# A change to a kernel

A Trainium2 kernel in raw Bass. Each change is traced through the code before it is run; then its result is given, and at the end why.

## The inputs

From the reference program:

~~~python
kernel_name = 'mk_adj_preln_d1_adj_r2_53883b'
_drawn_inputs = setup_inputs
def setup_inputs(seed: int=0):
    np.random.seed(seed)
    _w = jnp.asarray
    def _rec_inputs():
        import jax
        import jax.numpy as jnp
        _gk = jax.random.key(seed)
        x = 8.953e-05 + 1 * jax.random.normal(jax.random.fold_in(_gk, 1), (5000, 64), jnp.float32)
        _w = (1.0 + jnp.arange(5000, dtype=jnp.float32)) ** (-0.5)
        _w = _w / _w.mean()
        _pij = jnp.clip(0.0032 * _w[:, None] * _w[None, :], 0.0, 1.0)
        _a = jax.random.uniform(jax.random.fold_in(_gk, 2), (5000, 5000)) < _pij
        _a = jnp.logical_or(_a, jnp.eye(5000, dtype=bool))
        _af = _a.astype(jnp.float32)
        _af = _af * jax.random.uniform(jax.random.fold_in(_gk, 3), (5000, 5000), jnp.float32, 0.05, 1)
        adj = _af
        return (x, adj)
    x, adj = _rec_inputs()
    def _L0_gnn_setup():
        import jax, jax.numpy as jnp
        import numpy as np
        N = 5000
        F = 64
        H = 64
        EPS = 1e-07
        key = jax.random.key(seed)
        k1, k2, k3, k4, k5 = jax.random.split(key, 5)
        x = jax.random.normal(k1, (N, F), dtype=jnp.float32)
        adj_matrix = jax.random.uniform(k2, (N, N), dtype=jnp.float32)
        num_neighbors = jax.random.uniform(k3, (N,), dtype=jnp.float32)
        fc_w = jax.random.normal(k4, (H, 2 * F), dtype=jnp.float32) / np.sqrt(2 * F)
        fc_b = jax.random.normal(k5, (H,), dtype=jnp.float32) * 0.01
        return {'x': x, 'adj_matrix': adj_matrix, 'num_neighbors': num_neighbors, 'fc_w': fc_w, 'fc_b': fc_b}
    _L0_gnn_all = _L0_gnn_setup()
    _L0_gnn_in = {k: v for k, v in _L0_gnn_all.items() if k in ('num_neighbors', 'fc_w', 'fc_b')}
    del _L0_gnn_all
    return {'x': x, 'adj': adj, 'L0_gnn_num_neighbors': _L0_gnn_in['num_neighbors'], 'L0_gnn_fc_w': _L0_gnn_in['fc_w'], 'L0_gnn_fc_b': _L0_gnn_in['fc_b']}
def setup_inputs(seed=0):
    import zlib
    import numpy as np
    out = dict(_drawn_inputs(seed))
    spreads = {}
    factors = {}
    for name, (base, spread) in spreads.items():
        noise = np.random.default_rng([zlib.crc32(name.encode()), seed]).standard_normal(out[name].shape)
        drawn = base * np.exp(spread * noise) if base else spread * noise
        out[name] = jnp.asarray(drawn.astype(out[name].dtype))
    for name, factor in factors.items():
        out[name] = (out[name] * factor).astype(out[name].dtype)
    return out
~~~

## The kernel

This version passes the check below.

~~~python
from contextlib import ExitStack
import numpy as np
import concourse.bass as bass
from concourse import mybir
ALU = mybir.AluOpType
ACT = mybir.ActivationFunctionType
F32 = mybir.dt.float32
F32R = mybir.dt.float32r
AX_X = mybir.AxisListType.X
P = 128
BANK = 512
BANK_TILES = BANK // P
RAW = 6
PLAIN = 2
SPLITS = RAW - 1
EXTRA = PLAIN
HALVES = 3
PEEL = (8, 20, 8)
LAST = 1
ROUND = 8
LN_EPS = 1e-5
DIV_EPS = 1e-7
def gnn_layer(nc, x, adj_t, num_neighbors, fc_t, fc_b, out):
    N, F = x.shape
    CH = N // P
    REM = N - CH * P
    TILES = CH + 1
    assert 0 < REM <= 32 and TILES % ROUND == 0 and all((CH - k - LAST) % RAW == 0 for k in PEEL) and 2 * F == P
    GROUPS = [(0, 16, 0), (16, 16, 4), (32, 8, 2)]
    G = len(GROUPS)
    assert sum(g[1] for g in GROUPS) == TILES
    WIDE = GROUPS[0][1] * P
    ROUNDS = TILES // ROUND
    REM_AT = 7
    SUMS_AT = HALVES - 1
    TRANSPOSE_AT = {1 + 3 * r: r for r in range(ROUNDS)}
    HT_AT = {c + HALVES: r for c, r in TRANSPOSE_AT.items()}
    SELF_AT = {c + 2: r for c, r in TRANSPOSE_AT.items()}
    SELF_OUT_AT = {c + HALVES: r for c, r in SELF_AT.items()}
    NEIGHBOR_AT = [{}, {6: 0, 12: 1}, {2: 2, 4: 3}]
    FINISH_AT = [{c + HALVES: r for c, r in k.items()} for k in NEIGHBOR_AT]
    def cols(g):
        t0, tiles, _ = GROUPS[g]
        return t0 * P, min(N, (t0 + tiles) * P) - t0 * P
    def banks(g):
        w = cols(g)[1]
        return [(GROUPS[g][2] + b, b * BANK, min(BANK, w - b * BANK)) for b in range(-(-w // BANK))]
    def plain(n, s):
        return s == PLAIN or (isinstance(n, int) and n < EXTRA)
    def split_index(q, s):
        return q * SPLITS + s - (s > PLAIN) - EXTRA
    def half_slot(s):
        return (s - (s > PLAIN)) % HALVES
    def half_slot_free(n, s):
        last = [s - d for d in range(1, RAW + 1) if (s - d) % RAW != PLAIN and half_slot((s - d) % RAW) == half_slot(s)][0]
        return n + (last - s) + 1
    with ExitStack() as ctx:
        def sb(name, shape, dt=F32):
            return ctx.enter_context(nc.sbuf_tensor(name, shape, dt))
        def sem(name):
            return ctx.enter_context(nc.semaphore(name))
        raw = [sb(f"raw{s}", [P, WIDE]) for s in range(RAW)]
        hi = [sb(f"hi{s}", [P, WIDE], F32R) for s in range(HALVES)]
        lo = [sb(f"lo{s}", [P, WIDE], F32R) for s in range(HALVES)]
        adj_rem = sb("adj_rem", [REM, WIDE])
        x_sb = sb("x_sb", [P, TILES, F])
        h_sb = sb("h_sb", [P, TILES, F])
        square = sb("square", [P, TILES, F])
        self_sb = sb("self_sb", [P, TILES, F])
        h_parts = sb("h_parts", [P, TILES, 2, F], F32R)
        w_split = [sb(f"w_split{s}", [P, 2 * F], F32R) for s in range(RAW)]
        w_plain = [sb(f"w_plain{s}", [P, 2 * F]) for s in range(PLAIN + 1)]
        w_rem = sb("w_rem", [REM, 2 * F])
        ht = [sb(f"ht{i}", [F + 1, ROUND * P]) for i in range(2)]
        sums = sb("sums", [P, WIDE])
        prod = sb("prod", [P, ROUND * F])
        w_self = sb("w_self", [F + 1, F])
        w_nbr = sb("w_nbr", [2 * F, F])
        nn = sb("nn", [P, TILES])
        rnn = sb("rnn", [P, TILES])
        ident = sb("ident", [P, P])
        mean = sb("mean", [P, TILES])
        var = sb("var", [P, TILES])
        std = sb("std", [P, TILES])
        rstd = sb("rstd", [P, TILES])
        psum = [ctx.enter_context(nc.psum_tensor(f"bank{b}", [P, BANK], F32)) for b in range(8)]
        T_BANKS, S_BANK, Y_BANK = (2, 3), 0, [1, 1, 0, 1, 0]
        x_cleared = sem("x_cleared")
        x_loaded = [sem("x_loaded_first"), sem("x_loaded_rest")]
        nn_cleared = sem("nn_cleared")
        nn_loaded = sem("nn_loaded")
        weights_loaded = sem("weights_loaded")
        raw_loaded = [sem(f"raw_loaded{s}") for s in range(RAW)]
        rem_loaded = sem("rem_loaded")
        ln_dve = sem("ln_dve")
        ln_act = sem("ln_act")
        ident_cleared = sem("ident_cleared")
        ident_ready = sem("ident_ready")
        ones_ready = sem("ones_ready")
        h_hi_done = sem("h_hi_done")
        h_lo_done = sem("h_lo_done")
        plain_cleared = sem("plain_cleared")
        rem_ready = sem("rem_ready")
        staged = sem("staged")
        hi_done = sem("hi_done")
        lo_done = sem("lo_done")
        pe_done = sem("pe_done")
        rem_done = sem("rem_done")
        ht_transposed = sem("ht_transposed")
        ht_copied = sem("ht_copied")
        self_summed = sem("self_summed")
        self_copied = sem("self_copied")
        sums_copied = sem("sums_copied")
        y_ready = sem("y_ready")
        combine = sem("combine")
        out_ready = sem("out_ready")
        stored = sem("stored")
        rnn_chain = sem("rnn_chain")
        table_loaded = sem("table_loaded")
        LN_OPS = 8
        PARTS = [(0, ROUND), (ROUND, TILES)]
        x_main = x[0:CH * P, :].rearrange("(p t) f -> p t f", t=CH)
        nn_main = num_neighbors[0:CH * P].rearrange("(p t) -> p t", t=CH)
        nn_rem = num_neighbors[CH * P:N].rearrange("(p t) -> p t", t=1)
        out_main = out[0:CH * P, :].rearrange("(p t) f -> p t f", t=CH)
        bias_row = fc_b.rearrange("(a f) -> a f", a=1)
        def bcast(v):
            return v.unsqueeze(2).to_broadcast([P, v.shape[1], F])
        def steps(eng, g, step, between=None):
            def written_out(c):
                n = g * CH + c
                step(c, n, n // RAW, n % RAW)
            for c in range(PEEL[g]):
                written_out(c)
                if between is not None:
                    between(c)
            with eng.Fori(0, (CH - PEEL[g] - LAST) // RAW) as it:
                for j in range(RAW):
                    c0 = PEEL[g] + j
                    n0 = g * CH + c0
                    step(it * RAW + c0, it * RAW + n0, it + n0 // RAW, n0 % RAW)
            for c in range(CH - LAST, CH):
                written_out(c)
        def started(n, back):
            return not isinstance(n, int) or n >= back
        block = ctx.enter_context(nc.Block())
        @block.sync
        def _(sp):
            def load(g):
                c0, w = cols(g)
                def step(c, n, q, s):
                    if started(n, RAW):
                        if not plain(n - RAW, s):
                            sp.wait_ge(lo_done, split_index(q - 1, s) + 1)
                        else:
                            sp.wait_ge(pe_done, n - RAW + 1)
                    k0 = c * P
                    sp.dma_start(raw[s][:, 0:w], adj_t[bass.ds(k0, P), c0:c0 + w]).then_inc(raw_loaded[s], 16)
                return step
            def load_rem(g):
                c0, w = cols(g)
                if g:
                    sp.wait_ge(rem_done, g)
                sp.dma_start(adj_rem[:, 0:w], adj_t[CH * P:N, c0:c0 + w]).then_inc(rem_loaded, 16)
            def store(t0, t1):
                n_rows = min(t1, CH) - t0
                sp.dma_start(out_main[:, t0:t0 + n_rows, :], self_sb[:, t0:t0 + n_rows, :]).then_inc(stored, 16)
            sp.dma_start(x_sb[:, 0:ROUND, :], x_main[:, 0:ROUND, :]).then_inc(x_loaded[0], 16)
            sp.dma_start(x_sb[:, ROUND:CH, :], x_main[:, ROUND:CH, :]).then_inc(x_loaded[1], 16)
            sp.wait_ge(x_cleared, 1)
            sp.dma_start(x_sb[0:REM, CH, :], x[CH * P:N, :]).then_inc(x_loaded[1], 16)
            def between(g):
                def other(c):
                    if c == REM_AT - 2:
                        load_rem(g)
                    if g == 0 and c == RAW - 1:
                        load_small()
                return other
            def load_small():
                sp.wait_ge(table_loaded, 1)
                sp.dma_start(nn[:, 0:CH], nn_main).then_inc(nn_loaded, 16)
                sp.dma_start(nn[0:REM, CH:TILES], nn_rem).then_inc(nn_loaded, 16)
                sp.dma_start(w_self[0:F, :], fc_t[0:F, :]).then_inc(weights_loaded, 16)
                sp.dma_start(w_self[F:F + 1, :], bias_row).then_inc(weights_loaded, 16)
                sp.dma_start(w_nbr[0:F, :], fc_t[F:2 * F, :]).then_inc(weights_loaded, 16)
                sp.dma_start(w_nbr[F:2 * F, :], fc_t[F:2 * F, :]).then_inc(weights_loaded, 16)
            for g in range(G):
                steps(sp, g, load(g), between(g))
                if g:
                    t0, tiles, _ = GROUPS[g - 1]
                    sp.wait_ge(out_ready, (t0 + tiles) // ROUND)
                    store(t0, t0 + tiles)
            t0, tiles, _ = GROUPS[G - 1]
            sp.wait_ge(out_ready, TILES // ROUND)
            store(t0, t0 + tiles)
            sp.dma_start(out[CH * P:N, :], self_sb[0:REM, CH, :]).then_inc(stored, 16)
            sp.wait_ge(stored, 16 * (G + 1))
        @block.gpsimd
        def _(pool):
            nc.gpsimd.memset(ident[:], 0.0).then_inc(ident_cleared, 1)
            pool.wait_ge(ident_cleared, 1)
            nc.gpsimd.affine_select(out=ident[:], in_=ident[:], compare_op=ALU.not_equal, fill=1.0, base=0,
                                    pattern=[[-1, P]], channel_multiplier=1).then_inc(ident_ready, 1)
            pool.wait_ge(plain_cleared, PLAIN + 2)
            pool.wait_ge(h_hi_done, 1)
            pool.wait_ge(h_lo_done, 1)
            def step(c, n, q, s):
                if started(n, RAW):
                    pool.wait_ge(pe_done, n - RAW + 1)
                if not plain(n, s):
                    nc.gpsimd.tensor_copy(w_split[s][:].rearrange("p (a b f) -> p a b f", a=1, b=2),
                                          h_parts[:, bass.ds(c, 1), :, :]).then_inc(staged, 1)
                else:
                    nc.gpsimd.tensor_copy(w_plain[s][:, 0:F].rearrange("p (a f) -> p a f", a=1),
                                          h_sb[:, bass.ds(c, 1), :]).then_inc(staged, 1)
            def rest_of_h(c):
                if c == ROUND - 1:
                    pool.wait_ge(h_hi_done, 2)
                    pool.wait_ge(h_lo_done, 2)
                    nc.gpsimd.tensor_copy(w_rem[:, 0:F], h_sb[0:REM, CH, :]).then_inc(rem_ready, 1)
            for g in range(G):
                steps(pool, g, step, rest_of_h if g == 0 else None)
        @block.scalar
        def _(act):
            act.wait_ge(nn_cleared, 1)
            nc.scalar.activation(std[:, 0:1], nn[:, 0:1], ACT.Sqrt).then_inc(table_loaded, 1)
            def high(g):
                w = cols(g)[1]
                def step(c, n, q, s):
                    if plain(n, s):
                        return
                    act.wait_ge(raw_loaded[s], 16 * q + 16)
                    free = half_slot_free(n, s)
                    if not isinstance(free, int) or free > 0:
                        act.wait_ge(pe_done, free)
                    nc.scalar.activation(hi[half_slot(s)][:, 0:w], raw[s][:, 0:w], ACT.Copy).then_inc(hi_done, 1)
                return step
            def ln_square(part):
                t0, t1 = PARTS[part]
                act.wait_ge(ln_dve, LN_OPS * part + 3)
                nc.scalar.activation(square[:, t0:t1, :], h_sb[:, t0:t1, :], ACT.Square).then_inc(ln_act, 1)
            def ln_std(part):
                t0, t1 = PARTS[part]
                act.wait_ge(ln_dve, LN_OPS * part + 5)
                nc.scalar.activation(std[:, t0:t1], var[:, t0:t1], ACT.Sqrt).then_inc(ln_act, 1)
            def split_h(part):
                t0, t1 = PARTS[part]
                act.wait_ge(ln_dve, LN_OPS * (part + 1))
                nc.scalar.activation(h_parts[:, t0:t1, 0, :], h_sb[:, t0:t1, :], ACT.Copy).then_inc(h_hi_done, 1)
            def copy_ht(r):
                for i, b in enumerate(T_BANKS):
                    act.wait_ge(ht_transposed, 2 * r + i + 1)
                    if r >= 2 and i == 0:
                        act.wait_ge(self_summed, r - 1)
                    nc.scalar.activation(ht[r % 2][0:F, i * BANK:(i + 1) * BANK], psum[b][0:F, :],
                                         ACT.Copy).then_inc(ht_copied, 1)
            def copy_sums(g):
                act.wait_ge(pe_done, CH * (g + 1))
                if g:
                    act.wait_ge(y_ready, (GROUPS[g - 1][0] + GROUPS[g - 1][1]) // ROUND)
                for b, c0, w in banks(g):
                    nc.scalar.activation(sums[:, c0:c0 + w], psum[b][:, 0:w], ACT.Copy).then_inc(sums_copied, 1)
            ln_square(0)
            ln_std(0)
            split_h(0)
            ln_square(1)
            for g in range(G):
                def between(c, g=g):
                    if g == 0 and c in (3, 4):
                        (ln_std, split_h)[c - 3](1)
                    if g and c == SUMS_AT:
                        copy_sums(g - 1)
                    if g == 1 and c in HT_AT:
                        copy_ht(HT_AT[c])
                steps(act, g, high(g), between)
            copy_sums(G - 1)
        @block.vector
        def _(dve):
            nc.vector.memset(x_sb[:, CH, :], 0.0).then_inc(x_cleared, 1)
            nc.vector.memset(nn[:], 1.0).then_inc(nn_cleared, 1)
            for i in range(2):
                nc.vector.memset(ht[i][F:F + 1, :], 1.0).then_inc(ones_ready, 1)
            for w in (*w_plain, w_rem):
                nc.vector.memset(w[:], 0.0).then_inc(plain_cleared, 1)
            def low(g):
                w = cols(g)[1]
                def step(c, n, q, s):
                    if plain(n, s):
                        return
                    dve.wait_ge(hi_done, split_index(q, s) + 1)
                    i = half_slot(s)
                    nc.vector.tensor_tensor(lo[i][:, 0:w], raw[s][:, 0:w], hi[i][:, 0:w].bitcast(F32),
                                            ALU.subtract).then_inc(lo_done, 1)
                return step
            def invert_neighbors():
                dve.wait_ge(nn_loaded, 32)
                nc.vector.tensor_scalar(nn[:], nn[:], DIV_EPS, None, ALU.add).then_inc(rnn_chain, 1)
                dve.wait_ge(rnn_chain, 1)
                nc.vector.reciprocal(rnn[:], nn[:]).then_inc(rnn_chain, 1)
            def center(part):
                t0, t1 = PARTS[part]
                if part:
                    dve.wait_ge(x_loaded[1], 32)
                else:
                    dve.wait_ge(x_loaded[0], 16)
                nc.vector.tensor_reduce(mean[:, t0:t1], x_sb[:, t0:t1, :], AX_X, ALU.add).then_inc(ln_dve, 1)
                dve.wait_ge(ln_dve, LN_OPS * part + 1)
                nc.vector.tensor_scalar(mean[:, t0:t1], mean[:, t0:t1], 1.0 / F, None, ALU.mult).then_inc(ln_dve, 1)
                dve.wait_ge(ln_dve, LN_OPS * part + 2)
                nc.vector.tensor_tensor(h_sb[:, t0:t1, :], x_sb[:, t0:t1, :], bcast(mean[:, t0:t1]),
                                        ALU.subtract).then_inc(ln_dve, 1)
            def variance(part):
                t0, t1 = PARTS[part]
                dve.wait_ge(ln_act, 2 * part + 1)
                nc.vector.tensor_reduce(var[:, t0:t1], square[:, t0:t1, :], AX_X, ALU.add).then_inc(ln_dve, 1)
                dve.wait_ge(ln_dve, LN_OPS * part + 4)
                nc.vector.tensor_scalar(var[:, t0:t1], var[:, t0:t1], 1.0 / F, LN_EPS, ALU.mult,
                                        ALU.add).then_inc(ln_dve, 1)
            def normalize(part):
                t0, t1 = PARTS[part]
                dve.wait_ge(ln_act, 2 * part + 2)
                nc.vector.reciprocal(rstd[:, t0:t1], std[:, t0:t1]).then_inc(ln_dve, 1)
                dve.wait_ge(ln_dve, LN_OPS * part + 6)
                nc.vector.tensor_tensor(h_sb[:, t0:t1, :], h_sb[:, t0:t1, :], bcast(rstd[:, t0:t1]),
                                        ALU.mult).then_inc(ln_dve, 1)
                dve.wait_ge(ln_dve, LN_OPS * part + 7)
                nc.vector.tensor_scalar(h_sb[:, t0:t1, :], h_sb[:, t0:t1, :], 0.0, None, ALU.max).then_inc(ln_dve, 1)
            def low_h(part):
                t0, t1 = PARTS[part]
                dve.wait_ge(h_hi_done, part + 1)
                nc.vector.tensor_tensor(h_parts[:, t0:t1, 1, :], h_sb[:, t0:t1, :],
                                        h_parts[:, t0:t1, 0, :].bitcast(F32), ALU.subtract).then_inc(h_lo_done, 1)
            def copy_self(r):
                dve.wait_ge(self_summed, r + 1)
                nc.vector.tensor_copy(self_sb[:, r * ROUND:(r + 1) * ROUND, :],
                                      psum[S_BANK][:].rearrange("p (t f) -> p t f", f=F)).then_inc(self_copied, 1)
            def finish(r):
                t = slice(r * ROUND, (r + 1) * ROUND)
                p3 = prod[:].rearrange("p (t f) -> p t f", f=F)
                dve.wait_ge(y_ready, r + 1)
                if r == 0:
                    dve.wait_ge(rnn_chain, 2)
                nc.vector.tensor_tensor(p3, psum[Y_BANK[r]][:].rearrange("p (t f) -> p t f", f=F),
                                        bcast(rnn[:, t]), ALU.mult).then_inc(combine, 1)
                dve.wait_ge(combine, 2 * r + 1)
                dve.wait_ge(self_copied, r + 1)
                nc.vector.tensor_tensor(self_sb[:, t, :], p3, self_sb[:, t, :], ALU.add).then_inc(combine, 1)
                dve.wait_ge(combine, 2 * r + 2)
                nc.vector.scalar_tensor_tensor(self_sb[:, t, :], self_sb[:, t, :], 0.0, x_sb[:, t, :],
                                               ALU.max, ALU.add).then_inc(out_ready, 1)
            center(0)
            variance(0)
            normalize(0)
            low_h(0)
            center(1)
            variance(1)
            for g in range(G):
                def between(c, g=g):
                    if g == 0 and c in (3, 4):
                        (normalize, low_h)[c - 3](1)
                    if g == 0 and c == PEEL[g] - 1:
                        invert_neighbors()
                    if g == 1 and c in SELF_OUT_AT:
                        copy_self(SELF_OUT_AT[c])
                    if c in FINISH_AT[g]:
                        finish(FINISH_AT[g][c])
                steps(dve, g, low(g), between)
            finish(GROUPS[G - 1][0] // ROUND)
        @block.tensor
        def _(pe):
            def transpose_h(r):
                if r:
                    pe.wait_ge(ht_copied, 2 * r)
                else:
                    pe.wait_ge(sums_copied, len(banks(0)))
                for i in range(ROUND):
                    t = r * ROUND + i
                    b = T_BANKS[i // BANK_TILES]
                    last = nc.tensor.transpose(psum[b][0:F, (i % BANK_TILES) * P:(i % BANK_TILES + 1) * P],
                                               h_sb[:, t, :], ident[:])
                    if i % BANK_TILES == BANK_TILES - 1:
                        last.then_inc(ht_transposed, 1)
            def self_part(r):
                pe.wait_ge(ht_copied, 2 * (r + 1))
                if r:
                    pe.wait_ge(self_copied, r)
                for i in range(ROUND):
                    last = nc.tensor.matmul(psum[S_BANK][:, i * F:(i + 1) * F],
                                            ht[r % 2][:, i * P:(i + 1) * P], w_self[:], start=True, stop=True)
                last.then_inc(self_summed, 1)
            def neighbor_part(r, g):
                i0 = r * ROUND - GROUPS[g][0]
                before = sum(len(banks(k)) for k in range(g))
                pe.wait_ge(sums_copied, before + min(len(banks(g)), -(-(i0 + ROUND) // BANK_TILES)))
                users = [k for k in range(r) if Y_BANK[k] == Y_BANK[r]]
                if users:
                    pe.wait_ge(combine, 2 * users[-1] + 1)
                for i in range(ROUND):
                    last = nc.tensor.matmul(psum[Y_BANK[r]][:, i * F:(i + 1) * F],
                                            sums[:, (i0 + i) * P:(i0 + i + 1) * P], w_nbr[:], start=True, stop=True)
                last.then_inc(y_ready, 1)
            def remainder(g):
                pe.wait_ge(rem_ready, 1)
                pe.wait_ge(rem_loaded, 16 * (g + 1))
                for b, c0, w in banks(g):
                    last = nc.tensor.matmul(psum[b][:, 0:w], w_rem[:], adj_rem[:, c0:c0 + w], start=False, stop=False)
                last.then_inc(rem_done, 1)
            def multiply(g):
                def step(c, n, q, s):
                    first = isinstance(c, int) and c == 0
                    end = isinstance(c, int) and c == CH - 1
                    pe.wait_ge(staged, n + 1)
                    if not plain(n, s):
                        i = half_slot(s)
                        pe.wait_ge(hi_done, split_index(q, s) + 1)
                        for b, c0, w in banks(g):
                            nc.tensor.matmul(psum[b][:, 0:w], w_split[s][:], hi[i][:, c0:c0 + w],
                                             start=first, stop=False)
                        pe.wait_ge(lo_done, split_index(q, s) + 1)
                        for b, c0, w in banks(g):
                            last = nc.tensor.matmul(psum[b][:, 0:w], w_split[s][:], lo[i][:, c0:c0 + w],
                                                    start=False, stop=end)
                    else:
                        pe.wait_ge(raw_loaded[s], 16 * q + 16)
                        for b, c0, w in banks(g):
                            last = nc.tensor.matmul(psum[b][:, 0:w], w_plain[s][:], raw[s][:, c0:c0 + w],
                                                    start=first, stop=end)
                    last.then_inc(pe_done, 1)
                return step
            for g in range(G):
                if g == 2:
                    pe.wait_ge(ht_copied, 2 * (TILES // ROUND))
                def between(c, g=g):
                    if c == REM_AT:
                        remainder(g)
                    if g == 1 and c in SELF_AT:
                        self_part(SELF_AT[c])
                    if g == 1 and c in TRANSPOSE_AT:
                        transpose_h(TRANSPOSE_AT[c])
                    if c in NEIGHBOR_AT[g]:
                        neighbor_part(NEIGHBOR_AT[g][c], g - 1)
                steps(pe, g, multiply(g), between)
                if g == 0:
                    pe.wait_ge(ident_ready, 1)
                    pe.wait_ge(ones_ready, 2)
                    pe.wait_ge(weights_loaded, 64)
            neighbor_part(GROUPS[G - 1][0] // ROUND, G - 1)
def kernel(x, adj, L0_gnn_num_neighbors, L0_gnn_fc_w, L0_gnn_fc_b):
    import concourse.bacc as _bacc
    from concourse.bass_utils import run_bass_kernel_spmd as _run
    x = np.ascontiguousarray(x)
    n, f = x.shape
    whole = n // P * P
    order = np.concatenate([np.arange(whole).reshape(P, whole // P).T.ravel(), np.arange(whole, n)])
    arrays = {
        "x": x,
        "adj_t": np.ascontiguousarray(np.asarray(adj)[order][:, order].T),
        "num_neighbors": np.ascontiguousarray(L0_gnn_num_neighbors),
        "fc_t": np.ascontiguousarray(np.asarray(L0_gnn_fc_w).T),
        "fc_b": np.ascontiguousarray(L0_gnn_fc_b),
    }
    nc = _bacc.Bacc("TRN2", target_bir_lowering=False, num_devices=1)
    args = [nc.dram_tensor(k, v.shape, mybir.dt.from_np(v.dtype), kind="ExternalInput").ap() for k, v in arrays.items()]
    out = nc.dram_tensor("out", (n, f), F32, kind="ExternalOutput").ap()
    gnn_layer(nc, *args, out)
    r = _run(nc, [arrays], core_ids=[0])
    return r.results[0]["out"]
~~~

## The check

Each version is built for the chip and then run in the instruction-level simulator with its race detector on. The run must end, and the outputs must be finite and agree with the reference within bounds. A version can fail by a data race, a semaphore race, a deadlock, NaN or inf, wrong values, a read of memory that it has not written, or a refusal by the build. The simulator fills memory that was never written with NaN and refuses most reads of bytes that still belong to an earlier tile.

## Change 1, to the kernel above

~~~diff
--- before.py
+++ after.py
@@ -10,12 +10,12 @@
 P = 128
 BANK = 512
 BANK_TILES = BANK // P
-RAW = 6
-PLAIN = 2
+RAW = 7
+PLAIN = 4
 SPLITS = RAW - 1
-EXTRA = PLAIN
+EXTRA = 3
 HALVES = 3
-PEEL = (8, 20, 8)
+PEEL = (10, 17, 10)
 LAST = 1
 ROUND = 8
 LN_EPS = 1e-5
@@ -33,11 +33,11 @@
     ROUNDS = TILES // ROUND
     REM_AT = 7
     SUMS_AT = HALVES - 1
-    TRANSPOSE_AT = {1 + 3 * r: r for r in range(ROUNDS)}
+    TRANSPOSE_AT = {1: 0, 4: 1, 7: 2, 9: 3, 11: 4}
     HT_AT = {c + HALVES: r for c, r in TRANSPOSE_AT.items()}
     SELF_AT = {c + 2: r for c, r in TRANSPOSE_AT.items()}
     SELF_OUT_AT = {c + HALVES: r for c, r in SELF_AT.items()}
-    NEIGHBOR_AT = [{}, {6: 0, 12: 1}, {2: 2, 4: 3}]
+    NEIGHBOR_AT = [{}, {5: 0, 8: 1}, {2: 2, 5: 3}]
     FINISH_AT = [{c + HALVES: r for c, r in k.items()} for k in NEIGHBOR_AT]
     def cols(g):
         t0, tiles, _ = GROUPS[g]
@@ -69,7 +69,7 @@
         self_sb = sb("self_sb", [P, TILES, F])
         h_parts = sb("h_parts", [P, TILES, 2, F], F32R)
         w_split = [sb(f"w_split{s}", [P, 2 * F], F32R) for s in range(RAW)]
-        w_plain = [sb(f"w_plain{s}", [P, 2 * F]) for s in range(PLAIN + 1)]
+        w_plain = {s: sb(f"w_plain{s}", [P, 2 * F]) for s in (*range(EXTRA), PLAIN)}
         w_rem = sb("w_rem", [REM, 2 * F])
         ht = [sb(f"ht{i}", [F + 1, ROUND * P]) for i in range(2)]
         sums = sb("sums", [P, WIDE])
@@ -201,7 +201,7 @@
             pool.wait_ge(ident_cleared, 1)
             nc.gpsimd.affine_select(out=ident[:], in_=ident[:], compare_op=ALU.not_equal, fill=1.0, base=0,
                                     pattern=[[-1, P]], channel_multiplier=1).then_inc(ident_ready, 1)
-            pool.wait_ge(plain_cleared, PLAIN + 2)
+            pool.wait_ge(plain_cleared, len(w_plain) + 1)
             pool.wait_ge(h_hi_done, 1)
             pool.wait_ge(h_lo_done, 1)
             def step(c, n, q, s):
@@ -266,8 +266,8 @@
             ln_square(1)
             for g in range(G):
                 def between(c, g=g):
-                    if g == 0 and c in (3, 4):
-                        (ln_std, split_h)[c - 3](1)
+                    if g == 0 and c in (3, 5):
+                        (ln_std, split_h)[c // 5](1)
                     if g and c == SUMS_AT:
                         copy_sums(g - 1)
                     if g == 1 and c in HT_AT:
@@ -280,7 +280,7 @@
             nc.vector.memset(nn[:], 1.0).then_inc(nn_cleared, 1)
             for i in range(2):
                 nc.vector.memset(ht[i][F:F + 1, :], 1.0).then_inc(ones_ready, 1)
-            for w in (*w_plain, w_rem):
+            for w in (*w_plain.values(), w_rem):
                 nc.vector.memset(w[:], 0.0).then_inc(plain_cleared, 1)
             def low(g):
                 w = cols(g)[1]
@@ -356,8 +356,8 @@
             variance(1)
             for g in range(G):
                 def between(c, g=g):
-                    if g == 0 and c in (3, 4):
-                        (normalize, low_h)[c - 3](1)
+                    if g == 0 and c in (3, 5):
+                        (normalize, low_h)[c // 5](1)
                     if g == 0 and c == PEEL[g] - 1:
                         invert_neighbors()
                     if g == 1 and c in SELF_OUT_AT:
~~~

### Trace

1. The diff, hunk by hunk.
- Constants: RAW 6 to 7, PLAIN 2 to 4, EXTRA now 3, PEEL (10, 17, 10). This touches every slot index, `raw`, `w_split`, the half slots and the loop bounds.
- TRANSPOSE_AT and NEIGHBOR_AT: new steps for banks 0 to 3, `ht`, `sums` and their semaphores.
- `w_plain`: a dict with keys 0, 1, 2, 4.
- Pool: waits for `len(w_plain) + 1` on `plain_cleared`.
- Scalar and vector: the second half of the part 1 layer norm moves from c=4 to c=5, and the memset loop runs over `w_plain.values()`.

2. Asserts and trip counts. N=5000 gives CH=39, REM=8, TILES=40. 39-10-1=28 and 39-17-1=21 are both multiples of 7. The loops make 4, 3 and 4 trips. They start at n=10 (s=3), n=56 (s=0) and n=88 (s=4). The assert holds.

3. Space per partition, in bytes: raw 57344, hi and lo 49152, adj_rem 8192, x/h/square/self 40960, h_parts 20480, w_split 3584, w_plain 2048, w_rem 512, ht 8192, sums 8192, prod 2048, w_self and w_nbr 512, six small ones 960, ident 512. The sum is 202688. The Trainium skill's SBUF page gives about 208 KiB usable, so it fits with about 10,100 to spare.

4. Does `split_index` count without gaps? It is 6q + s - (s>4) - 3. n=3 gives 0, n=5 gives 1, n=6 gives 2, n=7 gives 3, n=10 gives 6. The middle case n=56 (q=8, s=0) gives 45; n=55 (q=7, s=6) gives 42+6-1-3=44. It is contiguous, and n=4, 11, 18 are skipped as plain.

5. Half slots: s=0,1,2,3,5,6 map to 0,1,2,0,1,2. Six splits per period of 7 is a multiple of 3, so the rotation holds across the wrap. `half_slot_free`: s=0 finds d=4 (s=3), s=1 finds d=3 (s=5), s=2 d=3 (s=6), s=3 d=3 (s=0), s=5 d=4 (s=1), s=6 d=4 (s=2). Each waits for `pe_done` of the true last user. At n=3 the value is 1, which is tile 0, a plain one; harmless. `lo` follows, since its writer waits for `hi_done`.

6. Reuse of `raw`. For n=7, 8, 9 `plain(n - RAW, s)` is true because n-7 is 0, 1, 2, so the load waits for `pe_done` 1, 2, 3. From n=10 in the loop n is an expression, and n-7=3 is the first split tile there; waits are on `lo_done` 1. Is the peel long enough to keep 0 to 2 as ints? 10 = RAW + EXTRA, exactly enough. Slot 4 always waits for `pe_done`.

7. Weights. Pool at n=0, 1, 2 and at s=4 writes `w_plain[s]`; the keys 0, 1, 2, 4 cover it. The tensor engine uses the same `plain(n, s)`. Columns F to 2F come from memsets: four plus `w_rem` is 5 increments, and Pool waits for 5. The tensor engine sees this through `staged`. `w_split[0]` is first written at n=7, before its matmul, also behind `staged`.

8. Start and stop. n=0 is plain, `start=first`. n=39 has s=4, so group 1 starts with a plain tile: M=128 with zero columns above F, so all partitions of the bank are started. n=116 has s=4 and ends with `stop=end`. n=38 (s=3) and n=77 (s=0) end as splits. All closed by lines in `multiply`.

9. Part 1 of the layer norm. `c // 5` gives 0 for 3 and 1 for 5. ACT: high(3), ln_std(1) waits for `ln_dve` 13, from variance(1) before the loop. DVE: low(3), normalize(1) waits for `ln_act` 4. ACT at c=5: high(5) waits for `pe_done` 2, split_h(1) waits for `ln_dve` 16. DVE at c=5: low, then low_h on `h_hi_done` 2. Pool needs both at c=7, before `w_rem`; the tensor engine needs `rem_ready` at c=7. Nothing in c≤5 needs tile 7, so no cycle. Sync issues load_rem at c=5 and load_small at c=6.

10. Are all callbacks inside the peel of 17? HT_AT is {4,7,10,12,14}, SELF_AT {3,6,9,11,13}, SELF_OUT_AT {6,9,12,14,16}, FINISH {8,11}. The largest is 16. In group 2: 2, 5, 5, 8, all under 10.

11. Deadlock in group 1, tile by tile for the tensor engine.
- c=1: transpose 0 needs `sums_copied` 4. ACT reaches copy_sums after high(41), which needs `pe_done` 38, then 39. Met.
- c=3: self 0 needs `ht_copied` 2; ACT c=4, n=43 needs `pe_done` 41, with 43 reached.
- c=6: self 1 needs `ht_copied` 4 (ACT c=7, n=46 plain) and `self_copied` 1 (DVE c=6, after `self_summed` 1). Met.
- c=9: self 2 needs `ht_copied` 6: ACT c=10, n=49 needs 46; 49 reached. `self_copied` 2 comes at DVE c=9.
- c=11: self 3 needs `ht_copied` 8 and `self_copied` 3, both at c=12 on their engines. High of n=51 (s=2) needs `pe_done` 49; 51 reached. The load of n=51 needs only the split of 44. DVE's finish(1) at c=11 needs `y_ready` 2, from c=8. Met.
- c=13: self 4 needs `ht_copied` 10 (ACT c=14, n=53 plain, transpose 4 done at c=11) and `self_copied` 4 (DVE c=14). Met.

12. `ht` reuse: copy_ht(2), (3), (4) wait for `self_summed` 1, 2, 3, the last readers of that buffer. Banks 2 and 3: transpose r waits for `ht_copied` 2r, and group 2 waits for 10.

13. Bank 1 and bank 0. neighbor 0 at c=5 follows `sums_copied` 4. neighbor 1 at c=8 waits for `combine` 1, which DVE gives in finish(0) at c=8, with `self_copied` 1 from c=6 and `y_ready` 1 from c=5. neighbor 2 writes bank 0 at group 2, c=2: is copy_self(4) finished? It precedes low of n=56 and later in the DVE queue, and the tensor engine waits for `lo_done` of n=78 to 80. The Trainium skill states that the VectorE queue is strict FIFO, and that a held-off start follows the pipeline drain; this orders the read far ahead. neighbor 3 waits for `combine` 3, neighbor 4 for 5.

14. `sums` reuse: copy_sums(1) at group 2, c=2 waits for `y_ready` 2 and `pe_done` 78; neighbor 2 waits for `sums_copied` 6. copy_sums(2) waits for 4, given at c=5. The out_ready counts 2, 4, 5 are unchanged.

15. Weighing. No fault was found in indices, space, order or legality. The riskiest new access is the reload of slots 0 to 2 at n=7 to 9 against the plain matmuls, closed by `sp.wait_ge(pe_done, n - RAW + 1)` with the peel of 10; the tightest wait chain is self 3 at c=11, closed by `half_slot_free` giving 49. The forecast is that the version will pass.

Verdict before the run: it passes the check (chance of passing: 90 in 100).

### Result

The version passed the check.

## Why change 1 passed

A near version deadlocked:

~~~text
DeadlockException: Deadlock detected!
simulate(): machine quiescent with 47 timeline(s) still parked — deadlock:
  core 0 I-1137: parked on SemWait { wait: SyncWait { sync_type: semaphore, id: 123, ant_name: Some("hi_done"), wait_mode: sem_ge_imm, wait_value: Some(34), wait_reg: None }, receive_overhead_ns: 7 }
  core 0 I-1500: parked on SemWait { wait: SyncWait { sync_type: semaphore, id: 131, ant_name: Some("sums_copied"), wait_mode: sem_ge_imm, wait_value: Some(4), wait_reg: None }, receive_overhead_ns: 29 }
[cut]
~~~

From that version to this one (the hunks that bear on the fault; 5 others are left out):

~~~diff
--- before.py
+++ after.py
@@ -11,10 +11,10 @@
 BANK = 512
 BANK_TILES = BANK // P
-RAW = 6
-PLAIN = 2
+RAW = 7
+PLAIN = 4
 SPLITS = RAW - 1
-EXTRA = PLAIN
-HALVES = 4
-PEEL = (8, 20, 8)
+EXTRA = 3
+HALVES = 3
+PEEL = (10, 17, 10)
 LAST = 1
 ROUND = 8
@@ -34,9 +34,9 @@
     REM_AT = 7
     SUMS_AT = HALVES - 1
-    TRANSPOSE_AT = {1 + 3 * r: r for r in range(ROUNDS)}
+    TRANSPOSE_AT = {1: 0, 4: 1, 7: 2, 9: 3, 11: 4}
     HT_AT = {c + HALVES: r for c, r in TRANSPOSE_AT.items()}
     SELF_AT = {c + 2: r for c, r in TRANSPOSE_AT.items()}
     SELF_OUT_AT = {c + HALVES: r for c, r in SELF_AT.items()}
-    NEIGHBOR_AT = [{}, {6: 0, 12: 1}, {2: 2, 4: 3}]
+    NEIGHBOR_AT = [{}, {5: 0, 8: 1}, {2: 2, 5: 3}]
     FINISH_AT = [{c + HALVES: r for c, r in k.items()} for k in NEIGHBOR_AT]
     def cols(g):
~~~

The easiest break is at the start of group 1. The tensor engine stops in `transpose_h(0)`, after tile n=40, on `pe.wait_ge(sums_copied, len(banks(0)))` with `pe_done` at 41. ACT must reach `copy_sums(0)` without needing more.

Here HALVES is 3, so `SUMS_AT = HALVES - 1` is 2. ACT passes `high` up to n=41 (s=6), where `half_slot_free` gives 41-4+1=38; `copy_sums(0)` itself needs 39. Both are at most 41.

The near version had HALVES 4 with RAW 6. SUMS_AT was then 3, so ACT had to pass n=42 (s=0) first. Five split slots over four halves gave s=5 and s=0 the same half 0, so `half_slot_free(42, 0)` was 42, which needs tile 41. The tensor engine stood before tile 41.

The message fits: `sums_copied` value 4 is the transpose wait, and `hi_done` value 34 is `split_index(7, 0) + 1` = 35-2+1, the low half of n=42. The message prints no ACT line (it is cut), so the ACT link is traced from the code. The rule comes from the code: no ACT wait before `copy_sums(0)` may exceed the `pe_done` value at which the tensor engine stops for it. In the kernel before the change, HALVES 3 gave 38 at n=41 as well.

The trace in hindsight. Step 11's first item decided it: "needs `pe_done` 38, then 39. Met." holds against 41 reached.

Step 15 is too strong in "the tightest wait chain is self 3 at c=11": its slack is 51-49=2, and self 0 (43-41) and the first `copy_sums` (41-39) have 2 as well.

Step 13 rests on the order of the VectorE queue. No tensor wait names `self_copied` 5, so bank 0's reuse hangs on `lo_done` from later VectorE instructions. The pages say the queue is FIFO, and also that an instruction that is not held starts before the pipe empties. The pass settles this for the simulator only; on the chip it is not run.

The remaining doubts about space are settled by the build, and those about counts and deadlock by the simulated run.

To carry over. When a change alters the number of buffer slots or split halves in a hand-synchronised pipeline, recompute the reuse wait of each tile that an engine must pass before a callback another engine blocks on. Compare it with the count that engine has reached when it blocks.
